# A change to a kernel

A Trainium2 kernel in raw Bass. Each change is traced through the code before it is run; then its result is given, and at the end why.

## The inputs

From the reference program:

~~~python
kernel_name = 'mk_xattn_ffn_d2_seqx_r4_0f9454'
~~~

The reference program's inputs, by name, type and shape:

~~~text
x: float32 [1, 2048, 256]
ctx_1024: float32 [1, 1601, 256]
L0_xattn_Wq: float32 [256, 128]
L0_xattn_Wk: float32 [256, 128]
L0_xattn_Wv: float32 [256, 128]
L0_xattn_Wo: float32 [128, 256]
L0_xattn_bo: float32 [256]
L0_xattn_Wfc: float32 [256, 256]
L0_xattn_ln_gamma: float32 [256]
L0_xattn_ln_beta: float32 [256]
L0_ffn_router_w: float32 [8, 256]
L0_ffn_expert_bias: float32 [8]
L0_ffn_w1: float32 [8, 512, 256]
L0_ffn_w3: float32 [8, 512, 256]
L0_ffn_w2: float32 [8, 256, 512]
L0_ffn_sw1: float32 [2, 512, 256]
L0_ffn_sw3: float32 [2, 512, 256]
L0_ffn_sw2: float32 [2, 256, 512]
L1_xattn_Wq_c: float32 [256, 256]
L1_xattn_bq_c: float32 [256]
L1_xattn_Wk_s: float32 [256, 256]
L1_xattn_bk_s: float32 [256]
L1_xattn_Wv_s: float32 [256, 256]
L1_xattn_bv_s: float32 [256]
L1_xattn_Wq_s: float32 [256, 256]
L1_xattn_bq_s: float32 [256]
L1_xattn_Wk_c: float32 [256, 256]
L1_xattn_bk_c: float32 [256]
L1_xattn_Wv_c: float32 [256, 256]
L1_xattn_bv_c: float32 [256]
L1_xattn_Wg: float32 [256, 512]
L1_xattn_bg: float32 [256]
L1_ffn_gate_W: float32 [8, 256]
L1_ffn_expert_W: float32 [8, 256, 256]
L1_ffn_out_W: float32 [256, 256]
~~~

## The kernel

This version passes the check below. Parts that the changes do not touch are left out, as marked.

~~~python
import concourse.bass as bass
from concourse import mybir
from contextlib import ExitStack
F32 = mybir.dt.float32
F32R = mybir.dt.float32r
I32 = mybir.dt.int32
ALU = mybir.AluOpType
ACT = mybir.ActivationFunctionType
AX = mybir.AxisListType.X
ds = bass.ds
P = 128
D = 256
DC = D // P
S = 2048
NT = S // P
C = 1601
NC = -(-C // P)
# ... lines 18 to 33 left out
def build(nc, A, out):
    top = ExitStack()
    with top:
# ... lines 37 to 40 left out
        banks = [top.enter_context(nc.psum_tensor(f"bank{i}", [P, 512], F32)) for i in range(0, 4)]
        wide = top.enter_context(nc.psum_tensor("wide", [P, 4 * 512], F32))
        X = sb(top, "X", [P, NT * D])
        ident = sb(top, "ident", [P, P])
        MV = sb(top, "MV", [P, 2 * NT])
        RSTD = sb(top, "RSTD", [P, NT])
        SHIFT = sb(top, "SHIFT", [P, NT])
# ... lines 48 to 50 left out
        GAMMA, BETA, BFC, BV_S, BV_C, BG = (rows[:, j * D:(j + 1) * D] for j in range(6))
        BIASE = rows[:, 6 * D:6 * D + E]
        cols = sb(top, "cols", [P, 16])
        BO, BQC, BKS, BQS, BKC = (cols[:, 2 * j:2 * j + 2] for j in range(5))
# ... lines 55 to 76 left out
        def start_loads(sp):
            for dst, dram, sem in waiting_loads:
                sp.dma_start(dst, dram.rearrange("(c p) n -> p c n", p=P)).then_inc(sem, 16)
# ... lines 80 to 86 left out
        def closing_expert(raw, w_hi, w_lo, XT_hi, XT_lo, w12, pos, rows_out, first_back, raw_loaded, fw_hi, fw_lo, kept_s):
            tag = "s1"
            NB, FC, TB = S // 512, F // P, 4
            with ExitStack() as ctx:
# ... lines 91 to 163 left out
                def _(act):
# ... lines 165 to 170 left out
                    def normalise(b):
                        act.wait_ge(inv, 4 * b + 4)
                        if b:
                            act.wait_ge(turned, 2 * b)
                        for t in range(TB):
                            i = b * TB + t
                            act.activation(xn[:, tile(t)], X[:, tile(i)], ACT.Identity, bias=SHIFT[:, i:i + 1],
                                           scale=RSTD[:, i:i + 1]).then_inc(normal, 1)
# ... lines 179 to 354 left out
        def experts(raw, w_hi, w_lo, XT_hi, XT_lo, Fx, LG, w12, pos, table):
# ... lines 356 to 392 left out
            with ExitStack() as outer:
# ... lines 394 to 436 left out
                with ExitStack() as ctx:
# ... lines 438 to 527 left out
                    def _(act):
# ... lines 529 to 534 left out
                        for b in range(NB):
                            for c in range(FC):
# ... lines 537 to 541 left out
                                if b == 0 and c == 1:
                                    act.activation(ones[:, :], ident[:, :], ACT.Identity, bias=1.0, scale=0.0).then_inc(whole, 1)
# ... lines 544 to 1043 left out
        def first_attention(Q_hi, Q_lo, scale, K_hi, K_lo, V_hi, V_lo, wof, router, wfc, Fx, XT_hi, XT_lo, LG, on_sync,
# ... lines 1045 to 1050 left out
            with ExitStack() as ctx:
# ... lines 1052 to 1074 left out
                ob, jb = banks[2], banks[3]
# ... lines 1076 to 1087 left out
                def real(j):
                    return 0 <= j < nq
# ... lines 1090 to 1223 left out
                def _(act):
# ... lines 1225 to 1235 left out
                    def finish(i):
                        act.wait_ge(pv_done, i + 1)
                        act.activation(sum_lo[:, :], ob[:, P:2 * P], ACT.Copy).then_inc(f_act, 1)
                    def normalise(j):
                        z = tokens(Fx, j)
                        act.wait_ge(inv1, 3 * j + 3)
                        act.activation(z, z, ACT.Identity, bias=SHIFT[:, j:j + 1], scale=RSTD[:, j:j + 1]).then_inc(normal1, 1)
# ... lines 1243 to 1343 left out
                def _(dve):
# ... lines 1345 to 1350 left out
                    def maximum(i, g):
                        dve.wait_ge(s_done, i * G + g + 1)
                        dve.reduce_max(part[:, g:g + 1], wide[:, 512 * g:512 * g + min(512, nk_cols - 512 * g)],
                                       AX).then_inc(chain, 1)
# ... lines 1355 to 1359 left out
                    def finish(i):
                        t = total[:, i:i + 1]
                        dve.wait_ge(exp_done, i + 1)
                        dve.tensor_tensor(t, rsum[:, 0, i:i + 1], rsum[:, 1, i:i + 1], ALU.add).then_inc(inv_done, 1)
                        dve.wait_ge(f_act, i + 1)
                        if i >= 2:
                            dve.wait_ge(cx_split, i - 1)
                        dve.tensor_tensor(cx[:, i % 2, :], ob[:, 0:P], sum_lo[:, :], ALU.add).then_inc(summed, 1)
                        dve.wait_ge(inv_done, 2 * i + 1)
                        dve.reciprocal(RI[:, i:i + 1], t).then_inc(inv_done, 1)
# ... lines 1370 to 1386 left out
                    def keep_logits(j):
                        dve.wait_ge(logits_done, j + 1)
                        dve.tensor_tensor(LG[:, j, :], jb[:, 0:E], BIASE, ALU.add).then_inc(half_kept, 1)
                        dve.wait_ge(half_kept, j + 1)
                        dve.tensor_tensor(LG[:, j, :], jb[:, E:2 * E], LG[:, j, :], ALU.add).then_inc(kept, 1)
# ... lines 1392 to 1514 left out
        def cross_phase(raw, raw_loaded, folded_dram, fw_hi, fw_lo, K_hi, K_lo, scores_f, kept_s, kept_c):
# ... lines 1516 to 1520 left out
            SG, CG = 6, 8
            GROUPS = [(2 * g, 2 if g < SG - 1 else 3) for g in range(SG)] + [(2 * q, 2) for q in range(CG)]
            NG = SG + CG
# ... lines 1524 to 1536 left out
            group_of = [g for g in range(NG) for _ in range(count[g])]
            NBLK = first[NG]
            NSB = first[SG]
# ... lines 1540 to 1544 left out
            def closes(n):
                return n + 1 == first[group_of[n] + 1]
# ... lines 1547 to 1549 left out
            behind = [[] for _ in range(NBLK)]
# ... lines 1551 to 1558 left out
            for g in range(SG + 2, NG):
                for b in range(count[g]):
                    behind[first[g - 1] + b - 4].append(first[g] + b)
            scored_at = {m: n for n in range(NBLK) for m in behind[n]}
# ... lines 1563 to 1568 left out
            def reached(n, ahead):
                m = 0
                while m < NBLK and m <= n + ahead and open_from(group_of[m]) <= n:
# ... lines 1572 to 1578 stand in the diff
                pt = sb(ctx, "pt", [P, 3, 2, 512], F32R)
                top = sb(ctx, "top", [P, 4])
                inverse_sum = sb(ctx, "inverse_sum", [P, 4])
                t_s = sb(ctx, "t_s", [P, NT])
                t_c = sb(ctx, "t_c", [P, NC])
                rt_raw = sb(ctx, "rt_raw", [P, DC * E])
                row_i = sb(ctx, "row_i", [P, NC], I32)
                row_f = sb(ctx, "row_f", [P, NC])
# ... lines 1587 to 1609 left out
                inter, c2s, dif, gl = (raw[:, o:o + 512].rearrange("p (k n) -> p k n", k=2)
# ... lines 1611 to 1668 left out
                (unit_done, unit_high, unit_low) = sems(ctx, "unit_done unit_high unit_low")
# ... lines 1670 to 1680 left out
                (between, copied, mixed, turned, in_high, in_low, gated, biased, squashed, moved, stat, inv, normal, x_turned,
                 x_high, x_low, first_done, first_kept, soft, soft_exped, second_done, added, out_done, stored) = sems(
                    ctx, "between copied mixed turned in_high in_low gated biased squashed moved stat inv normal x_turned "
# ... lines 1684 to 1686 left out
                mb = banks[3]
                turning = [wide[:, 1024:1536], wide[:, 1536:2048]]
                LAST = NT - 1
                def jb(i):
# ... lines 1691 to 1698 stand in the diff
                NKS = len(KS)
# ... lines 1700 to 1707 stand in the diff
                    return slice((3 * 4 + 2 * h) * P, (3 * 4 + 2 * h + 2) * P)
# ... lines 1709 to 1725 left out
                def real(i):
                    return 0 <= i < NT
                @blk.sync
                def _(sp):
# ... lines 1730 to 1741 left out
                    sp.wait_ge(low_done, NSB)
                    for i in range(3):
                        token_back(i)
                    sp.wait_ge(finished, NC)
# ... lines 1746 to 1753 left out
                def _(pe):
                    pe.sem_inc(unit_done, 2)
                    def unit(u):
                        kind, b, h = UNITS[u]
                        if u >= 3:
                            pe.wait_ge(unit_low, u - 2)
                        bank = unit_bank(u)
                        if kind == "v":
                            x = slice(b * P, (b + 1) * P)
                            for c in range(DC):
                                m = mm3(pe, bank[:, 0:D + 2], XT_hi[:, c, x], XT_lo[:, c, x], wv[0][:, c, :], wv[1][:, c, :],
                                        c == 0, c == DC - 1)
                        else:
                            x, y = slice(b * 512, (b + 1) * 512), slice(h * P, (h + 1) * P)
                            for c in range(DC):
                                m = mm3(pe, bank[:, :], wk[0][:, c, y], wk[1][:, c, y], XT_hi[:, c, x], XT_lo[:, c, x],
                                        c == 0, c == DC - 1)
                        m.then_inc(unit_done, 1)
# ... lines 1772 to 1778 left out
                    def key_unit(j):
                        b, h = KS[j]
                        u, n = NU + j, ks_width[b]
                        pe.wait_ge(unit_low, u - 1)
# ... lines 1783 to 1787 left out
                        m.then_inc(unit_done, 1)
                    def value_unit(i):
                        u = NV + i
                        pe.wait_ge(unit_low, u - 1)
                        if i < 0:
# ... lines 1793 to 1797 left out
                            m.then_inc(unit_done, 1)
# ... lines 1799 to 1803 left out
                        m.then_inc(unit_done, 1)
                    def score(n):
                        g = group_of[n]
                        w, x = width(g), slice(GROUPS[g][0] * P, GROUPS[g][0] * P + width(g))
                        q_hi, q_lo = (XT_hi, XT_lo) if in_cross(g) else (CT_hi, CT_lo)
                        if n >= 2:
                            pe.wait_ge(evacuated, n - 1)
# ... lines 1811 to 1817 stand in the diff
                                m = mm3(pe, score_bank[n % 2][:, j * w:(j + 1) * w], K_hi[:, c, y], K_lo[:, c, y], q_hi[:, c, x], q_lo[:, c, x],
                                        j == 0 and c == 0, k == keys_of(n)[-1] and c == DC - 1)
                        m.then_inc(scored, 1)
                    def max_turn(g):
                        pe.wait_ge(folded, g + 1)
                        if g:
                            pe.wait_ge(lowered, first[g])
                        for t in range(GROUPS[g][1]):
                            n = chunk(g, t)
                            m = pe.transpose(mb[0:n, t * P:(t + 1) * P], mx[:, t * P:t * P + n], ident[:, :])
# ... lines 1828 to 1834 left out
                    def weighted(n):
# ... lines 1836 to 1838 left out
                        if n == 0:
                            pe.wait_ge(unit_low, NU)
                        elif g == SG:
                            pe.wait_ge(unit_low, NV + min(NC, keys_of(n)[-1] + 1))
                        hi, lo = pt[:, n % 3, 0, :], pt[:, n % 3, 1, :]
                        for t in range(GROUPS[g][1]):
                            if opens(n) and g:
                                pe.wait_ge(finished, tiles_before[g - 1] + min(t + 1, GROUPS[g - 1][1]))
                            dst = weighted_bank[t][0:chunk(g, t), :]
                            for j, k in enumerate(keys_of(n)):
                                x = slice(j * w + t * P, j * w + t * P + chunk(g, t))
                                pe.matmul(dst[:, 0:D + 2], hi[:, x], v_hi(k), start=opens(n) and j == 0, stop=False)
                                pe.matmul(dst[:, 0:D], hi[:, x], v_lo(k), start=False, stop=False)
                                m = pe.matmul(dst[:, 0:D + 2], lo[:, x], v_hi(k), start=False, stop=closes(n) and k == keys_of(n)[-1])
                            if closes(n) and t + 1 < GROUPS[g][1]:
                                m.then_inc(summed, 1)
                        m.then_inc(weighted_done, 1)
# ... lines 1856 to 1868 stand in the diff
                            m = pe.matmul(two(dst), t, CT_lo[:, :, x], start=False, stop=r == touching[i][-1])
                        m.then_inc(between, 1)
# ... lines 1871 to 1876 stand in the diff
                                                 ident[:, :])
                        m.then_inc(turned, 1)
                    def gate(i):
# ... lines 1880 to 1882 left out
                        for c in range(2 * DC):
                            m = mm3(pe, jb(i)[:, 0:D], gin_hi[:, c, :], gin_lo[:, c, :], g_hi[:, c, :], g_lo[:, c, :],
                                    c == 0, c == 2 * DC - 1)
                        m.then_inc(gated, 1)
                    def x_turn(i):
                        pe.wait_ge(normal, i + 1)
                        if i == 1:
                            pe.wait_ge(finished, NC)
                        elif 1 < i < LAST:
                            pe.wait_ge(out_done, i - 1)
                        for c in range(DC):
                            m = pe.transpose(xb(i)[:, c * P:(c + 1) * P], xn[:, c * P:(c + 1) * P], ident[:, :])
                        m.then_inc(x_turned, 1)
                    def first_products(i):
                        if i == 0:
                            pe.wait_ge(late_low, 4)
                        pe.wait_ge(x_low, i + 1)
                        x_hi, x_lo = xt(i)
                        for c in range(DC):
                            m = mm3(pe, xb(i)[:, 0:D + E], x_hi[:, c, :], x_lo[:, c, :], ewa[0][:, c, :], ewa[1][:, c, :],
                                    c == 0, c == DC - 1)
                        m.then_inc(first_done, 1)
                    def second_product(i):
                        pe.wait_ge(first_kept, i + 1)
                        x_hi, x_lo = xt(i)
                        for c in range(DC):
                            m = mm3(pe, xb(i)[:, 0:D], x_hi[:, c, :], x_lo[:, c, :], ewb[0][:, c, :], ewb[1][:, c, :],
                                    c == 0, c == DC - 1)
                        m.then_inc(second_done, 1)
# ... lines 1912 to 1952 stand in the diff
                    score(9)
# ... lines 1954 to 1957 left out
                    for n in range(NBLK):
# ... lines 1959 to 1962 left out
                        for m in behind[n]:
# ... lines 1964 to 1968 left out
                        closing_step(b, u, v)
                        for g in range(1, NG):
                            if max_step(g) == n:
                                max_turn(g)
# ... lines 1973 to 1978 stand in the diff
                    turn(LAST)
                    first_products(LAST - 2)
                    second_product(LAST - 2)
                    gate(LAST)
                    x_turn(LAST - 1)
                    first_products(LAST - 1)
                    x_turn(LAST)
                    second_product(LAST - 1)
                    first_products(LAST)
                    second_product(LAST)
                @blk.scalar
                def _(act):
                    def unit(u):
                        kind, b, h = UNITS[u]
                        act.wait_ge(unit_done, u + 1)
                        bank = unit_bank(u)
                        if kind == "k":
                            act.activation(K_hi[:, h, b * 512:(b + 1) * 512], bank[:, :], ACT.Identity,
# ... lines 1997 to 2005 stand in the diff
                    def token_high(h):
# ... lines 2007 to 2009 left out
                    def fold_weight(k):
# ... lines 2011 to 2017 stand in the diff
                            act.activation(wq[0][:, :, D:D + 2], BQC.unsqueeze(2).to_broadcast([P, DC, 2]), ACT.Copy)
                            m = act.activation(wq[0][:, :, 0:D], src, ACT.Copy)
                        else:
                            act.wait_ge(unit_done, NU)
# ... lines 2022 to 2029 left out
                    def key_unit(j):
                        b, h = KS[j]
                        n = ks_width[b]
                        act.wait_ge(unit_done, NU + j + 1)
                        act.activation(K_hi[:, h, b * 512:b * 512 + n], unit_bank(NU + j)[:, 0:n], ACT.Identity,
                                       bias=kept_c[:, 2 * h:2 * h + 1]).then_inc(unit_high, 1)
                    def value_unit(i):
                        u = NV + i
                        act.wait_ge(unit_done, u + 1)
                        if i < 0:
                            act.activation(t_c[:, EARLY[0]:NC], unit_bank(u)[:, 0:2 * len(EARLY):2], ACT.Identity,
                                           bias=kept_c[:, 4:5]).then_inc(unit_high, 1)
# ... lines 2042 to 2044 left out
                    def evacuate(n):
# ... lines 2046 to 2056 left out
                        if n < first[1]:
                            act.wait_ge(unit_low, 1 + max(UNITS.index(("v", k, 0)) for k in keys_of(n)))
                        if g == SG + 2:
                            act.wait_ge(rows_split, NC)
                        if g == SG:
                            act.wait_ge(unit_low, NV + sum(k not in EARLY for k in range(keys_of(n)[-1] + 1)))
                        for j, k in enumerate(keys_of(n)):
                            m = act.activation(place(n)[:, j * w:(j + 1) * w], score_bank[n % 2][:, j * w:(j + 1) * w], ACT.Identity,
                                               bias=(t_c if in_cross(g) else t_s)[:, k:k + 1])
                        m.then_inc(evacuated, 1)
# ... lines 2067 to 2074 left out
                    def exponent(n):
                        act.wait_ge(lowered, n + 1)
                        act.activation(place(n), place(n), ACT.Exp, scale=scale).then_inc(exped, 1)
                    def high(n):
# ... lines 2079 to 2082 left out
                        act.activation(pt[:, n % 3, 0, 0:width(group_of[n]) * len(keys_of(n))], src, ACT.Copy).then_inc(high_done, 1)
                    def keep_first(i):
                        act.wait_ge(first_done, i + 1)
                        if i >= 2:
                            act.wait_ge(added, i - 1)
                        act.activation(first_product[:, i % 2, :], xb(i)[:, 0:D + E], ACT.Copy).then_inc(first_kept, 1)
                    def x_split(i):
                        act.wait_ge(x_turned, i + 1)
                        if i >= 2:
                            act.wait_ge(second_done, i - 1)
                        act.activation(xt(i)[0], two(xb(i)[:, 0:D]), ACT.Copy).then_inc(x_high, 1)
                    def soft_exponent(i):
                        act.wait_ge(soft, 8 * i + 2)
                        act.activation(ex3[:, i % 2, :], ex3[:, i % 2, :], ACT.Exp, accum_out=sm3[:, i % 2, 0:1]).then_inc(soft_exped, 1)
                    def gate_high(i):
# ... lines 2098 to 2100 left out
                        act.activation(gin_hi, jb(i)[:, :].rearrange("p (c n) -> p c n", c=2 * DC), ACT.Copy).then_inc(in_high, 1)
                    def squash(i):
                        act.wait_ge(biased, i + 1)
                        act.activation(gl[:, i % 2, :], gl[:, i % 2, :], ACT.Tanh, scale=0.5).then_inc(squashed, 1)
                    def copy(i):
                        act.wait_ge(between, i + 1)
                        if i == 0:
                            act.wait_ge(late_low, 3)
# ... lines 2109 to 2115 stand in the diff
                            act.wait_ge(x_turned, i)
                        act.activation(xn, token(i), ACT.Identity, bias=SHIFT[:, i:i + 1],
                                       scale=RSTD[:, i:i + 1]).then_inc(normal, 1)
                    act.activation(V_hi[:, :].rearrange("p (k n) -> p k n", n=D + 2)[:, :, D:D + 2],
# ... lines 2120 to 2135 stand in the diff
                    spread_max(0)
                    evacuate(9)
# ... lines 2138 to 2145 left out
                    exponent(2)
                    evacuate(12)
# ... lines 2148 to 2182 stand in the diff
                        if k == 0:
                            act.wait_ge(unit_done, NV + NC)
                            act.wait_ge(weighted_done, NSB)
                        act.wait_ge(finished, z)
                        act.activation(of_rows(CT_hi, a, z), rows_of(a, z), ACT.Copy).then_inc(rows_high, 1)
                    for n in range(NBLK):
                        b, u, v = post(n)
                        early_step(b, u, v)
# ... lines 2191 to 2200 stand in the diff
                            evacuate(m)
                        if n == 7:
# ... lines 2203 to 2205 left out
                        late_step(b, u, v)
# ... lines 2207 to 2209 left out
                        if NSB <= n < NSB + 4:
                            k = n - NSB
                            if k == 0:
                                act.wait_ge(rawg_loaded, 16)
                                act.wait_ge(rt_loaded, 16)
                                act.wait_ge(folded_loaded, 16)
# ... lines 2216 to 2221 stand in the diff
                    x_split(LAST - 2)
                    squash(LAST - 1)
                    keep_first(LAST - 2)
                    squash(LAST)
                    soft_exponent(LAST - 2)
                    normalise(LAST - 1)
                    x_split(LAST - 1)
                    normalise(LAST)
                    keep_first(LAST - 1)
                    soft_exponent(LAST - 1)
# ... lines 2232 to 2235 left out
                def _(pool):
                    four = slice(12, 16)
                    r, h = RSTD[:, four], SHIFT[:, four]
                    pool.iota(row_i[:, :], pattern=[[P, NC]], base=0, channel_multiplier=1).then_inc(row_known, 1)
# ... lines 2240 to 2242 left out
                    pool.tensor_scalar(no_key[:, :], row_f[:, NC - 1:NC], C - 0.5, -1.0e30, ALU.is_gt, ALU.mult).then_inc(row_known, 1)
# ... lines 2244 to 2256 left out
                    def tents_of(i):
# ... lines 2258 to 2270 left out
                        if i == 0:
                            pool.wait_ge(unit_done, NV + NC)
                            pool.wait_ge(weighted_done, NSB)
# ... lines 2274 to 2282 left out
                    def mix(i):
                        pool.wait_ge(copied, i + 1)
                        pool.wait_ge(finished, NC + i + 1)
# ... lines 2286 to 2289 left out
                        pool.tensor_tensor(token(i), token(i), inter[:, i % 2, :], ALU.add).then_inc(mixed, 1)
# ... lines 2291 to 2308 left out
                def _(dve):
                    def unit(u):
                        kind, b, h = UNITS[u]
                        bank = unit_bank(u)
                        dve.wait_ge(unit_high, u + 1)
                        if kind == "k":
                            s = slice(b * 512, (b + 1) * 512)
                            dve.scalar_tensor_tensor(out=K_lo[:, h, s], in0=bank[:, :], scalar=kept_s[:, 2 * h:2 * h + 1],
                                                     in1=K_hi[:, h, s].bitcast(F32), op0=ALU.add,
                                                     op1=ALU.subtract).then_inc(unit_low, 1)
                        else:
                            dve.tensor_tensor(v_lo(b), bank[:, 0:D], v_hi(b)[:, 0:D].bitcast(F32), ALU.subtract)
                            dve.tensor_scalar(t_s[:, b:b + 1], bank[:, D:D + 1], kept_s[:, 4:5], None, ALU.add).then_inc(unit_low, 1)
# ... lines 2322 to 2346 left out
                    def key_unit(j):
# ... lines 2348 to 2351 left out
                        dve.scalar_tensor_tensor(out=K_lo[:, h, s], in0=unit_bank(NU + j)[:, 0:n], scalar=kept_c[:, 2 * h:2 * h + 1],
                                                 in1=K_hi[:, h, s].bitcast(F32), op0=ALU.add,
                                                 op1=ALU.subtract).then_inc(unit_low, 1)
                    def value_unit(i):
# ... lines 2356 to 2358 left out
                        if i < 0:
                            dve.wait_ge(row_known, 3)
                            dve.tensor_tensor(t_c[:, NC - 1:NC], t_c[:, NC - 1:NC], no_key[:, :], ALU.add).then_inc(unit_low, 1)
# ... lines 2362 to 2365 left out
                        m.then_inc(unit_low, 1)
                    def maximum(n):
                        g = group_of[n]
                        w = width(g) * len(keys_of(n))
                        dve.wait_ge(evacuated, n + 1)
# ... lines 2371 to 2392 left out
                    def subtract(n):
# ... lines 2394 to 2397 left out
                        dve.tensor_tensor(x, x, mb[:, 0:w].unsqueeze(1).to_broadcast([P, k, w]), ALU.subtract).then_inc(lowered, 1)
# ... lines 2399 to 2403 left out
                    def finish(g, t):
# ... lines 2405 to 2413 left out
                        if in_cross(g):
# ... lines 2415 to 2419 left out
                            dst, bv = c2s[:, i % 2, :], BV_S
                        else:
# ... lines 2422 to 2424 left out
                            dst, bv = row(i), BV_C
                        dve.scalar_tensor_tensor(out=dst[0:n, :], in0=src[0:n, 0:D], scalar=one, in1=bv[0:n, :], op0=ALU.mult,
                                                 op1=ALU.add).then_inc(finished, 1)
                    def x_split(i):
                        dve.wait_ge(x_high, i + 1)
                        dve.tensor_tensor(xt(i)[1], two(xb(i)[:, 0:D]), xt(i)[0].bitcast(F32), ALU.subtract).then_inc(x_low, 1)
                    def gate_low(i):
                        dve.wait_ge(in_high, i + 1)
                        dve.tensor_tensor(gin_lo, jb(i)[:, :].rearrange("p (c n) -> p c n", c=2 * DC), gin_hi.bitcast(F32),
                                          ALU.subtract).then_inc(in_low, 1)
                    def bias(i):
                        dve.wait_ge(gated, i + 1)
                        if i >= 2:
                            dve.wait_ge(moved, 2 * i - 2)
                        dve.tensor_tensor(gl[:, i % 2, :], jb(i)[:, 0:D], BG, ALU.add).then_inc(biased, 1)
# ... lines 2440 to 2496 left out
                    for u in range(2):
                        unit(u)
                    for i in range(12, 16):
                        dve.bn_stats(out=stats[:, 6 * i:6 * i + 6], in_=X[:, tile(i)]).then_inc(stat3, 1)
# ... lines 2501 to 2515 stand in the diff
                    tops(0)
                    maximum(9)
                    fold_weight(1)
                    maximum(10)
# ... lines 2520 to 2525 left out
                    maximum(11)
                    subtract(3)
                    subtract(4)
                    maximum(12)
                    def soft_end(i):
                        for k in range(2, 8):
                            softly(i, k)
# ... lines 2533 to 2591 stand in the diff
                            key_unit(j)
                        for g in range(1, NG):
                            if max_step(g) == n:
                                tops(g)
                        if NSB <= n < NSB + 4:
                            hi, lo, src = late_weights[n - NSB]
                            dve.wait_ge(late_high, n - NSB + 1)
                            dve.tensor_tensor(lo, src, hi.bitcast(F32), ALU.subtract).then_inc(late_low, 1)
                    gate_low(LAST - 1)
                    move(LAST - 2, 0)
# ... lines 2602 to 2607 stand in the diff
                    add(LAST - 3, 0)
# ... lines 2609 to 2613 left out
                    x_split(LAST - 2)
                    bias(LAST)
# ... lines 2616 to 2634 left out
        with ExitStack() as ph:
# ... lines 2636 to 2660 left out
            with ExitStack() as ctx:
# ... lines 2662 to 2675 left out
                (stat, inv, normal_even, normal_odd, turned, t_high, t_low, unit_done, unit_high, unit_low) = sems(
# ... lines 2677 to 2681 left out
                UNITS = [("k", 0), ("v", 0), ("k", 1), ("v", 1), ("f", 0), ("k", 2), ("v", 2), ("q", 0), ("q", 1), ("q", 2), ("q", 3),
# ... lines 2683 to 2748 left out
                def _(act):
# ... lines 2750 to 2752 left out
                    def normalise(g):
                        act.wait_ge(inv, 4 * g + 4)
                        if g >= 2:
                            act.wait_ge(turned, g - 1)
                        for q in (1, 3):
                            i = 4 * g + q
                            act.activation(xn[:, g % 2, q * D:(q + 1) * D], X[:, i * D:(i + 1) * D], ACT.Identity,
                                           bias=SHIFT[:, i:i + 1], scale=RSTD[:, i:i + 1]).then_inc(normal_odd, 1)
# ... lines 2761 to 2768 left out
                    def high(u):
                        src, hi, _ = unit_parts(u)
                        act.wait_ge(unit_done, u + 1)
                        act.activation(hi, src, ACT.Copy).then_inc(unit_high, 1)
                    def second_weights():
                        act.wait_ge(ldo, 16 * 5)
                        act.wait_ge(ident_known, 1)
                        for c in range(DC):
                            act.activation(raw[:, nw + c * P:nw + (c + 1) * P], ident[:, :], ACT.Identity,
                                           bias=BO[:, c:c + 1], scale=0.0).then_inc(bo_spread, 1)
# ... lines 2779 to 2852 left out
                def _(dve):
# ... lines 2854 to 2860 left out
                    def normalise(g):
                        dve.wait_ge(inv, 4 * g + 2)
                        dve.wait_ge(stat, 8 * g + 8)
                        if g >= 2:
                            dve.wait_ge(turned, g - 1)
                        for q in (0, 2):
                            i = 4 * g + q
                            dve.tensor_scalar(xn[:, g % 2, q * D:(q + 1) * D], X[:, i * D:(i + 1) * D], MV[:, 2 * i:2 * i + 1],
                                              RSTD[:, i:i + 1], ALU.subtract, ALU.mult).then_inc(normal_even, 1)
# ... lines 2870 to 2873 left out
                    def low(u):
# ... lines 2875 to 2878 left out
                        dve.tensor_tensor(lo, src, hi.bitcast(F32), ALU.subtract).then_inc(unit_low, 1)
# ... lines 2880 to 2917 left out
                def _(pe):
# ... lines 2919 to 2928 left out
                    def unit(u):
                        kind, b = UNITS[u]
                        bank = bank_of(u)
                        if u >= 4:
                            pe.wait_ge(unit_low, u - 3)
# ... lines 2934 to 2968 left out
                        m.then_inc(unit_done, 1)
# ... lines 2970 to 3000 left out
                    pe.wait_ge(unit_low, 8)
# ... lines 3002 to 3045 left out
~~~

## The check

Each version is built for the chip and then run in the instruction-level simulator with its race detector on. The run must end, and the outputs must be finite and agree with the reference within bounds. A version can fail by a data race, a semaphore race, a deadlock, NaN or inf, wrong values, a read of memory that it has not written, or a refusal by the build. The simulator fills memory that was never written with NaN and refuses most reads of bytes that still belong to an earlier tile.

## Change 1, to the kernel above

~~~diff
--- before.py
+++ after.py
@@ -1572,7 +1572,8 @@
                     m += 1
                 return m
             sub_end = [reached(n, 5 if n < first[SG - 1] else 4) for n in range(-1, NBLK)]
-            high_end = [reached(n, 2) for n in range(-1, NBLK)]
+            exp_end = [sub_end[0]] + sub_end[0:NBLK]
+            high_end = [min(reached(n, 2), e) for n, e in zip(range(-1, NBLK), exp_end)]
             with ExitStack() as ctx:
                 V_hi = sb(ctx, "V1_hi", [P, NT * (D + 2)], F32R)
                 V_lo = sb(ctx, "V1_lo", [P, NT * D], F32R)
@@ -1691,8 +1692,8 @@
                     return score_bank[0] if i == LAST else banks[0]
                 def xb(i):
                     return score_bank[1] if i == LAST else banks[1 + i % 2]
-                UNITS = ([("k", b, h) for b in range(3) for h in range(DC)] + [("v", i, 0) for i in range(6)]
-                         + [("k", 3, h) for h in range(DC)] + [("v", i, 0) for i in range(6, NT)])
+                UNITS = ([("k", b, h) for b in range(3) for h in range(DC)] + [("v", i, 0) for i in range(8)]
+                         + [("k", 3, h) for h in range(DC)] + [("v", i, 0) for i in range(8, NT)])
                 NU = len(UNITS)
                 KS = [(b, h) for b in range(4) for h in range(DC)]
                 ks_width = [min(512, CP - 512 * b) for b in range(4)]
@@ -1700,8 +1701,8 @@
                 EARLY = range(10, NC)
                 NV = NU + NKS + 1
                 blk = ctx.enter_context(nc.Block())
-                def late_values(b):
-                    return range(14 + 2 * b, 16 + 2 * b) if b < 4 else range(17 + b, 18 + b) if 4 < b < 7 else range(0)
+                def late_units(b):
+                    return range(14 + 2 * b, 16 + 2 * b) if b < 5 else range(0)
                 def unit_bank(u):
                     return banks[u % 3] if u < NU else banks[u % 2]
                 def token_half(h):
@@ -1811,7 +1812,7 @@
                         if in_cross(g):
                             pe.wait_ge(unit_low, NU + NKS if n >= NSB + 6 else NU + min(NKS, 2 + 2 * ((n - NSB) // 2)))
                         else:
-                            pe.wait_ge(unit_low, 14)
+                            pe.wait_ge(unit_low, 6 if n < 6 else 16)
                         for j, k in enumerate(keys_of(n)):
                             y = slice(k * P, (k + 1) * P)
                             for c in range(DC):
@@ -1856,13 +1857,11 @@
                     def interpolate(i):
                         pe.wait_ge(tent_done, i + 1)
                         pe.wait_ge(rows_split, touching[i][-1] + 1)
-                        dst = jb(i)[:, 0:D]
+                        dst = mb[:, D:2 * D]
                         if i == 0:
-                            pe.wait_ge(unit_low, NV + NC)
-                        elif i == LAST:
-                            pe.wait_ge(evacuated, NBLK)
+                            pe.wait_ge(lowered, NSB)
                         else:
-                            pe.wait_ge(biased, i)
+                            pe.wait_ge(copied, i)
                         for n, r in enumerate(touching[i]):
                             t, x = tent(i)[:, n * P:(n + 1) * P], slice(r * P, (r + 1) * P)
                             pe.matmul(two(dst), t, CT_hi[:, :, x], start=n == 0, stop=False)
@@ -1871,6 +1870,12 @@
                     def turn(i):
                         pe.wait_ge(finished, NC + i + 1)
                         pe.wait_ge(copied, i + 1)
+                        if i == 0:
+                            pe.wait_ge(unit_low, NV + NC)
+                        elif i == LAST:
+                            pe.wait_ge(evacuated, NBLK)
+                        else:
+                            pe.wait_ge(biased, i)
                         for t, src in enumerate((c2s, inter)):
                             for c in range(DC):
                                 m = pe.transpose(jb(i)[:, t * D + c * P:t * D + (c + 1) * P], src[:, i % 2, c * P:(c + 1) * P],
@@ -1912,41 +1917,40 @@
                     def closing_step(b, u, v):
                         if b == 0 and real(u):
                             turn(u)
-                        if b == 1 and real(v - 2):
-                            x_turn(v - 2)
+                        if b == 0 and real(u - 2):
+                            second_product(u - 2)
                         if b == 1 and real(u):
                             gate(u)
+                        if b == 1 and real(v):
+                            interpolate(v)
                         if b == 2 and real(v - 2):
+                            x_turn(v - 2)
+                        if b == 3 and real(v - 2):
                             first_products(v - 2)
-                        if b == 2 and real(v):
-                            interpolate(v)
-                        if b == 3 and real(v - 2):
-                            second_product(v - 2)
                         if b == 3 and real(v):
                             turn(v)
-                        if b == 4 and real(u):
-                            x_turn(u)
+                        if b == 4 and real(v - 2):
+                            second_product(v - 2)
                         if b == 4 and real(v):
                             gate(v)
+                        if b == 4 and real(u + 2):
+                            interpolate(u + 2)
                         if b == 5 and real(u):
+                            x_turn(u)
+                        if b == 6 and real(u):
                             first_products(u)
-                        if b == 5 and real(u + 2):
-                            interpolate(u + 2)
-                        if b == 6 and real(u):
-                            second_product(u)
-                    for u in range(2, 6):
+                    for u in range(2, 9):
                         unit(u)
                     turn_tokens(0)
-                    unit(6)
+                    unit(9)
+                    unit(10)
                     turn_tokens(1)
-                    for u in range(7, 12):
+                    for u in range(11, 14):
                         unit(u)
                     pe.wait_ge(t_low3, 2)
-                    unit(12)
-                    unit(13)
                     for b in range(count[0]):
                         score(b)
-                        for u in late_values(b):
+                        for u in late_units(b):
                             unit(u)
                     score(8)
                     max_turn(0)
@@ -1973,6 +1977,7 @@
                             if spread_step(g) == n:
                                 spread_turn(g)
                     turn(LAST - 1)
+                    second_product(LAST - 3)
                     interpolate(LAST)
                     x_turn(LAST - 2)
                     gate(LAST - 1)
@@ -1997,9 +2002,9 @@
                                            bias=kept_s[:, 2 * h:2 * h + 1]).then_inc(unit_high, 1)
                         else:
                             act.activation(v_hi(b)[:, 0:D], bank[:, 0:D], ACT.Copy).then_inc(unit_high, 1)
-                    def normalise_last():
+                    def normalise_last(h):
                         act.wait_ge(inv3, 4)
-                        for t in range(4):
+                        for t in range(2 * h, 2 * h + 2):
                             i = 12 + t
                             act.activation(xn3[:, tile(t)], X[:, tile(i)], ACT.Identity, bias=SHIFT[:, i:i + 1],
                                            scale=RSTD[:, i:i + 1]).then_inc(normal3, 1)
@@ -2011,7 +2016,7 @@
                         act.wait_ge(raw_loaded[3 + k], 16)
                         src = two(raw[:, (3 + k) * 512:(4 + k) * 512])
                         if k == 0:
-                            act.wait_ge(unit_done, 14)
+                            act.wait_ge(unit_done, 16)
                             m = act.activation(wk[0], src, ACT.Copy)
                         elif k == 1:
                             act.activation(bk[0], BKS.unsqueeze(2).to_broadcast([P, DC, 2]), ACT.Copy)
@@ -2109,7 +2114,7 @@
                         if i >= 2:
                             act.wait_ge(mixed, i - 1)
                             act.wait_ge(turned, i - 1)
-                        act.activation(inter[:, i % 2, :], jb(i)[:, 0:D], ACT.Copy).then_inc(copied, 1)
+                        act.activation(inter[:, i % 2, :], mb[:, D:2 * D], ACT.Copy).then_inc(copied, 1)
                     def normalise(i):
                         act.wait_ge(inv, 3 * i + 3)
                         if i:
@@ -2120,16 +2125,20 @@
                                    ident[:, 0:2 * NT].rearrange("p (k n) -> p k n", n=2), ACT.Identity, bias=1.0, scale=0.0)
                     for u in range(4):
                         unit(u)
-                    normalise_last()
-                    for u in range(4, 7):
+                    normalise_last(0)
+                    unit(4)
+                    normalise_last(1)
+                    for u in range(5, 9):
                         unit(u)
                     token_high(0)
+                    unit(9)
+                    unit(10)
                     token_high(1)
-                    for u in range(7, 14):
+                    for u in range(11, 14):
                         unit(u)
                     for b in range(count[0]):
                         evacuate(b)
-                        for u in late_values(b):
+                        for u in late_units(b):
                             unit(u)
                     evacuate(8)
                     fold_weight(0)
@@ -2148,35 +2157,36 @@
                     exponent(3)
                     exponent(4)
                     def early_step(b, u, v):
+                        if b == 0 and real(u - 2):
+                            keep_first(u - 2)
                         if b == 1 and real(u):
                             gate_high(u)
-                        if b == 1 and real(v - 2):
-                            normalise(v - 2)
-                        if b == 2 and real(v - 2):
+                        if b == 3 and real(v - 2):
                             x_split(v - 2)
-                        if b == 3 and real(u):
-                            squash(u)
-                        if b == 3 and real(v):
-                            copy(v)
-                        if b == 3 and real(v - 2):
+                        if b == 4 and real(v - 2):
                             keep_first(v - 2)
                         if b == 4 and real(v):
                             gate_high(v)
+                        if b == 6 and real(u):
+                            x_split(u)
+                    def middle_step(b, u, v):
+                        if b == 1 and real(v - 2):
+                            normalise(v - 2)
+                        if b == 2 and real(v):
+                            copy(v)
+                        if b == 2 and real(u):
+                            squash(u)
                         if b == 4 and real(u):
                             normalise(u)
-                        if b == 5 and real(u):
-                            x_split(u)
-                        if b == 6 and real(u + 2):
+                        if b == 5 and real(u + 2):
                             copy(u + 2)
-                        if b == 6 and real(u):
-                            keep_first(u)
-                        if b == 6 and real(v):
+                        if b == 5 and real(v):
                             squash(v)
                     def late_step(b, u, v):
-                        if b == 3 and real(v - 2):
+                        if b == 0 and real(u - 2):
+                            soft_exponent(u - 2)
+                        if b == 4 and real(v - 2):
                             soft_exponent(v - 2)
-                        if b == 6 and real(u):
-                            soft_exponent(u)
                     late_weights = ((g_hi, rawg), (wa_hi, two(EW[:, 0, :])), (ewb[0], two(EW[:, 1, :])), (rt_hi, two(rt_raw[:, :])))
                     def rows_to_high(k):
                         a, z = ROW_CHUNKS[k]
@@ -2191,10 +2201,11 @@
                         for k in ((0,), (1, 2), (3,))[n - NSB] if NSB <= n < NSB + 3 else ():
                             rows_to_high(k)
                         for m in range(n, n + 6):
-                            if sub_end[n] <= m < sub_end[n + 1]:
+                            if exp_end[n] <= m < exp_end[n + 1]:
                                 exponent(m)
                             if high_end[n] <= m < high_end[n + 1]:
                                 high(m)
+                        middle_step(b, u, v)
                         for j in value_units_behind(n):
                             value_unit(j)
                         for m in behind[n]:
@@ -2216,6 +2227,8 @@
                             hi, src = late_weights[k]
                             act.activation(hi, src, ACT.Copy).then_inc(late_high, 1)
                     gate_high(LAST - 1)
+                    keep_first(LAST - 3)
+                    soft_exponent(LAST - 3)
                     copy(LAST)
                     normalise(LAST - 2)
                     gate_high(LAST)
@@ -2501,15 +2514,17 @@
                     dve.wait_ge(stat3, 4)
                     for i in range(12, 16):
                         dve.bn_aggr(out=MV[:, 2 * i:2 * i + 2], in_=stats[:, 6 * i:6 * i + 6]).then_inc(stat3, 1)
-                    for u in range(2, 7):
+                    for u in range(2, 9):
                         unit(u)
                     token_low(0)
+                    unit(9)
+                    unit(10)
                     token_low(1)
-                    for u in range(7, 14):
+                    for u in range(11, 14):
                         unit(u)
                     for b in range(count[0]):
                         maximum(b)
-                        for u in late_values(b):
+                        for u in late_units(b):
                             unit(u)
                     maximum(8)
                     fold_weight(0)
@@ -2533,59 +2548,61 @@
                     def soft_start(i):
                         softly(i, 0)
                         softly(i, 1)
-                    def closing_step(b, u, v):
+                    def early_step(b, u, v):
+                        if b == 1 and real(u):
+                            gate_low(u)
+                        if b == 2 and real(u):
+                            bias(u)
+                        if b == 3 and real(v - 2):
+                            x_split(v - 2)
+                        if b == 4 and real(v):
+                            gate_low(v)
+                        if b == 5 and real(v):
+                            bias(v)
+                        if b == 6 and real(u):
+                            x_split(u)
+                    def late_step(b, u, v):
                         if b == 0 and real(v - 2):
                             move(v - 2, 0)
                             move(v - 2, 1)
                             statistics(v - 2, 0)
                             statistics(v - 2, 1)
                         if b == 0 and real(u - 2):
+                            soft_start(u - 2)
+                        if b == 1 and real(u - 2):
                             soft_end(u - 2)
-                        if b == 1 and real(u - 2):
+                        if b == 2 and real(u - 2):
                             add(u - 2, 0)
                             add(u - 2, 1)
-                        if b == 1 and real(u):
-                            gate_low(u)
-                        if b == 2 and real(u):
-                            bias(u)
-                        if b == 2 and real(v - 2):
-                            x_split(v - 2)
                         if b == 3 and real(u):
                             move(u, 0)
                             move(u, 1)
                             statistics(u, 0)
                             statistics(u, 1)
-                        if b == 3 and real(v - 2):
+                        if b == 4 and real(v - 2):
                             soft_start(v - 2)
-                        if b == 4 and real(v - 2):
+                        if b == 5 and real(v - 2):
                             soft_end(v - 2)
-                        if b == 4 and real(v):
-                            gate_low(v)
-                        if b == 5 and real(u):
-                            x_split(u)
-                        if b == 5 and real(v):
-                            bias(v)
-                        if b == 5 and real(v - 2):
+                        if b == 6 and real(v - 2):
                             add(v - 2, 0)
                             add(v - 2, 1)
-                        if b == 6 and real(u):
-                            soft_start(u)
                     late_weights = ((g_hi, g_lo, rawg), (wa_hi, wa_lo, two(EW[:, 0, :])), (*ewb, two(EW[:, 1, :])),
                                     (rt_hi, rt_lo, two(rt_raw[:, :])))
                     for n in range(NBLK):
                         b, u, v = post(n)
+                        if closes(n):
+                            for t in range(GROUPS[group_of[n]][1]):
+                                finish(group_of[n], t)
+                        early_step(b, u, v)
+                        for m in behind[n - 1] if n else ():
+                            maximum(m)
                         for m in range(sub_end[n], sub_end[n + 1]):
                             subtract(m)
                         for m in range(high_end[n], high_end[n + 1]):
                             low(m)
-                        closing_step(b, u, v)
-                        if closes(n):
-                            for t in range(GROUPS[group_of[n]][1]):
-                                finish(group_of[n], t)
+                        late_step(b, u, v)
                         for j in value_units_behind(n):
                             value_unit(j)
-                        for m in behind[n]:
-                            maximum(m)
                         if n == 7:
                             folded_weight()
                         for j in key_units_behind(n):
@@ -2602,6 +2619,7 @@
                     move(LAST - 2, 1)
                     statistics(LAST - 2, 0)
                     statistics(LAST - 2, 1)
+                    soft_start(LAST - 3)
                     soft_end(LAST - 3)
                     bias(LAST - 1)
                     gate_low(LAST)
~~~

### Trace

1. The hunks in order.
- `high_end` is now capped by the new `exp_end`, which is `sub_end` one trip later.
- `UNITS` now has values 0..7 before key block 3.
- `late_units` replaces `late_values`.
- The self `score` waits on `unit_low` 6 or 16.
- `interpolate` writes `mb[:, D:2 * D]` (banks[3]) and waits on `lowered`/`copied`; the `jb` waits move to `turn`.
- PE `closing_step`, the prologue and the tail are reordered.
- ACT: `normalise_last` is split, `fold_weight(0)` waits on 16, `copy` reads `mb`, and a `middle_step` is added.
- DVE: `early_step`/`late_step` are added, `finish` goes first, `maximum` runs one trip later, and the tail gains `soft_start`.

2. Unit numbers. Units 0..5 are keys b0..2, 6..13 are values 0..7, 14 and 15 are key b3, and 16..23 are values 8..15. NU stays 24. PE issues 2..8, 9, 10, 11..13, then `late_units(0..4)` gives 14..23. ACT issues 0..3, 4, 5..8, 9, 10, 11..13 and the late units; DVE runs the same set. Each unit occurs once, in the same order on all three.

3. Is K ready for `score`? Block n<6 holds keys 2n and 2n+1, at most 11, which lie in b0..2, so `unit_low` 6 covers them. Blocks 6 and 7 hold keys 12..15, and 16 covers units 14 and 15. Those units read tokens 12..15, and `pe.wait_ge(t_low3, 2)` precedes them. `fold_weight(0)` overwrites wk after `unit_done` 16. With `sem_inc(unit_done, 2)` counting units 0 and 1, that is exactly through unit 15. Closed.

4. Can `evacuate` hang? `1 + max(UNITS.index(...))` gives 8 for n=0, 14 for n=3, 18 for n=4 (units 16 and 17, in `late_units(1)`) and 24 for n=7 (units 22 and 23, in `late_units(4)`). Each is issued on PE, ACT and DVE before that trip. `normalise_last(0)` and `(1)` both come before `token_high(0)`, so `normal3` still reaches 4. No hang here.

5. Trip order. Self groups 0..4 have 8 blocks and group 5 has 16, so NSB is 56. Cross groups have 7 blocks, so NBLK is 112. The guards and the tails fit u being the even tile of the preceding cross group and v being u+1; `post` itself is left out. On PE, `first_products(u)` at b=6 precedes `second_product(u)` at the next b=0, whose `first_kept` comes from ACT's early b=0. Then `soft_start` is at b=0, `soft_end` at b=1 and `add` at b=2. Tile 12 finishes in the tails: `second_product(LAST - 3)`, `keep_first`, `soft_exponent` and `soft_start` are all there, once each.

6. Does `copied` cycle? `interpolate(v)` at b=1 waits for `copy(u)`, which ACT ran at b=5 of the previous group. `copy(v)` at b=2 waits for `turned` v-1, and `turn(u)` was at b=0. `interpolate(u+2)` at b=4 waits for `copy(v)`. No cycle. `turn(i)` waits for `biased` i, so jb is free when it is overwritten, and `turn(LAST)` takes `evacuated` NBLK.

7. `exp_end`: in trip n ACT runs exponents from `sub_end[n-1]` up to `sub_end[n]`, at most n+4, inside `range(n, n + 6)`. The lower edge needs each group opened by the trip before its first block; `open_from` is left out. The cap keeps `high(m)` from preceding its exponent. `maximum` now follows one trip after `behind`, while `tops(g)` stays at `max_step(g)`, also left out. Neither can be decided here.

8. The bytes of `interpolate`'s new target. `max_turn` writes `mb[0:n, t * P:...]`, columns 0..255 for two-tile groups and 0..383 for group 5. `subtract` reads `mb[:, 0:w]`, with w 256 or 322. The first interpolation waits for `lowered` 56, so the 384-wide use is over; afterwards w = 256 = D. The byte ranges are disjoint. The next tile's write waits on `copied`, so the half's own reuse is ordered too.

9. But is the bank ordered? mb is one 2 KiB bank, and `subtract` on DVE reads all partitions of it. The Trainium skill's PSUM page states that a TensorE write and a VectorE access to one bank and quadrant at once collide even at disjoint columns, and that the guard must be by bank rather than address. So which wait separates `interpolate` from `subtract`? Its waits are `tent_done`, `rows_split`, then `lowered` NSB (i=0) or `copied` i. `lowered` NSB covers only self blocks. `copied` is ACT's count and says nothing of DVE's reads.

10. A middle trip, cross group with first block f, b=1. `reached(n, 4)` lets DVE subtract up to block n+4, so unless `open_from` holds it back there is about one block per trip, around f+5 here, reading `mb[:, 0:256]`. DVE runs `gate_low(u)` early in b=1 and goes straight on to `subtract`. PE runs `gate(u)` and, right after it, `interpolate(v)`. DVE's next wait on PE's gate is `bias(u)` at b=2, after that subtract. PE's knowledge of DVE comes through `low`, about two trips old. So neither `subtract` before `interpolate(v)` nor the reverse is enforced. The matmuls write banks[3] while DVE may be reading it.

11. The second pair: `copy` on ACT reads `mb[:, D:2 * D]` after `between`, beside DVE's `subtract` of the same bank. The same page counts ScalarE and VectorE reads together as a collision. Nothing orders these either. In the old version interpolation used `jb`, banks[0], whose users form a chain through `between`, `copied`, `turned`, `in_low`, `gated` and `biased`; the new placement leaves that chain.

12. Accumulation in mb: `interpolate` has start on its first matmul, and PE issues the whole chain without a transpose between. The cleared bits leave data in columns 0..255 intact for `subtract`. Values are therefore safe apart from the collision.

13. `finish` first on DVE at b=6: `weighted(n)` for the closing block needs `low(n)`, issued about two trips earlier under `reached(n, 2)`. c2s reuse follows `turn(u)` at b=0 and `turn(v)` at b=3. x_turn's `out_done` i-1 is met by the adds at b=2 and at the previous b=6. These close.

14. Weighing. Units, K readiness, `copied` and the tile order hold. The hidden `max_step` and `open_from` leave a small chance of a hang. The fault the printed lines show is the shared bank: PE's interpolation into `mb[:, D:2 * D]` against DVE's `mb[:, 0:w]`, with no wait between them, recurring through the cross groups. The bytes are disjoint, so a checker that looks only at bytes would let it through. The forecast is a PSUM bank conflict reported as a data race.

Verdict before the run: it fails with a data race (chance of passing: 38 in 100).

### Result

The version failed with a data race.

~~~text
PsumBankConflict: PSUM bank conflict (core 0): PE WRITE(bank3) and the earlier DVE READ(bank3) both use PSUM bank 3, partitions 0-31, and nothing orders them: the earlier instruction is DVE instruction #1246 and engine PE is only synchronized with DVE instructions through #1244.
Prior Instruction I-14321 : DVE TensorReduce wait:S[signal52]>=8 out=[dt.float32@top_set:[[4, 128], [1, 2]]] in=[dt.float32@bank3_set:[[512, 128], [128, 2], [1, 128]]] op=AluOpType.max axis=AxisListType.X  update:S[signal53]++1
Current Instruction I-9669 :  PE Matmult wait:S[signal56]>=56 out=[dt.float32@bank3_set+256:[[512, 128], [1, 256]]] in=[dt.float32r@CT_hi_set:[[3328, 128], [1664, 2], [1, 128]], dt.float32r@V1_hi_set+3354:[[4128, 128], [1, 128]]] start_tensor_calc=True stop_tensor_calc=False tile_size=(128, 128) tile_position=(0, 0) 
~~~

## Trying a fix

Step 9 found the fault: bank 3. `wait:S[signal56]>=56` with `bank3_set+256` is `interpolate(0)` behind `lowered` NSB. Its partner is a TensorReduce, likely in `tops`, rather than `subtract`. A repair must return interpolation to `jb`, with its `biased` wait, and shift the trips that wait affects.

~~~diff
--- before.py
+++ after.py
@@ -1858,9 +1858,11 @@
                         pe.wait_ge(tent_done, i + 1)
                         pe.wait_ge(rows_split, touching[i][-1] + 1)
-                        dst = mb[:, D:2 * D]
+                        dst = jb(i)[:, 0:D]
                         if i == 0:
-                            pe.wait_ge(lowered, NSB)
+                            pe.wait_ge(unit_low, NV + NC)
+                        elif i == LAST:
+                            pe.wait_ge(evacuated, NBLK)
                         else:
-                            pe.wait_ge(copied, i)
+                            pe.wait_ge(biased, i)
                         for n, r in enumerate(touching[i]):
                             t, x = tent(i)[:, n * P:(n + 1) * P], slice(r * P, (r + 1) * P)
@@ -1871,10 +1873,4 @@
                         pe.wait_ge(finished, NC + i + 1)
                         pe.wait_ge(copied, i + 1)
-                        if i == 0:
-                            pe.wait_ge(unit_low, NV + NC)
-                        elif i == LAST:
-                            pe.wait_ge(evacuated, NBLK)
-                        else:
-                            pe.wait_ge(biased, i)
                         for t, src in enumerate((c2s, inter)):
                             for c in range(DC):
@@ -1922,5 +1918,5 @@
                         if b == 1 and real(u):
                             gate(u)
-                        if b == 1 and real(v):
+                        if b == 2 and real(v):
                             interpolate(v)
                         if b == 2 and real(v - 2):
@@ -1934,5 +1930,5 @@
                         if b == 4 and real(v):
                             gate(v)
-                        if b == 4 and real(u + 2):
+                        if b == 5 and real(u + 2):
                             interpolate(u + 2)
                         if b == 5 and real(u):
@@ -2115,5 +2111,5 @@
                             act.wait_ge(mixed, i - 1)
                             act.wait_ge(turned, i - 1)
-                        act.activation(inter[:, i % 2, :], mb[:, D:2 * D], ACT.Copy).then_inc(copied, 1)
+                        act.activation(inter[:, i % 2, :], jb(i)[:, 0:D], ACT.Copy).then_inc(copied, 1)
                     def normalise(i):
                         act.wait_ge(inv, 3 * i + 3)
@@ -2168,4 +2164,6 @@
                         if b == 4 and real(v):
                             gate_high(v)
+                        if b == 6 and real(u + 2):
+                            copy(u + 2)
                         if b == 6 and real(u):
                             x_split(u)
@@ -2179,6 +2177,4 @@
                         if b == 4 and real(u):
                             normalise(u)
-                        if b == 5 and real(u + 2):
-                            copy(u + 2)
                         if b == 5 and real(v):
                             squash(v)
~~~

`interpolate` and `copy` leave bank 3, and the chain `biased`, `between`, `copied`, `turned` orders `jb` again. Interpolation moves to b=2 and b=5, where DVE's early `bias` of the same trip precedes it, so no cycle shows. The copy of u+2 moves to b=6, ahead of no value unit that it needs. The later `maximum` against the hidden `max_step` and the reordered tails remain the risk; a second fault could surface there. Chance of passing: 68 in 100.

The patched version passed the check.

The run confirms that leaving bank 3 removes the conflict; the patched version was not run on a chip. The patch cures the fault. It gives up the bank 3 target and starting interpolation a trip earlier, at b=1 and b=4. "A repair must return interpolation to `jb`" is false: waits ordering both sides of bank 3 could also serve. `tops` was guessed from left-out lines. No run tested the trip moves alone.

## Why change 1 failed

PSUM is guarded between engines by bank and quadrant, so disjoint columns accessed by another engine need a wait too. Before the change, `interpolate` wrote `jb(i)`. For tiles 1 to 14 that is banks[0], where `biased` i shows that DVE's last read for the previous tile is over. Tile 0 waited for the last value unit, and LAST, in score_bank[0], for `evacuated` NBLK.

On a chip the run would be harmed if the two overlap: the Trainium skill's PSUM page says a TensorE write and a VectorE access to one bank and quadrant collide even at disjoint columns. That page supplies the rule; the message shows the checker applying it.

The trace in hindsight. The forecast was right. Step 9 decided it: `lowered` NSB "covers only self blocks". Steps 8 to 10 named only `subtract` as the DVE reader, while the reported reader is a reduction; step 10 took a middle trip, where the same order is missing.

Step 10, "goes straight on to `subtract`", is false: `maximum(m)` for `behind[n - 1]` comes between. Its "about two trips old" is false too: `gate(u)`, issued just before `interpolate(v)`, needs the `gin_lo` that DVE's `gate_low(u)` writes in the same trip. Step 9's claim that `copied` "says nothing of DVE's reads" is also false: ACT's `exponent` of earlier blocks, which waits on `lowered`, comes before `copy`, so `copied` carries the older subtracts. Neither count reaches the DVE reads issued after them, so the missing order stands. Step 11, "used `jb`, banks[0]", is false for LAST, where `jb` is score_bank[0].

Step 11's second pair, `copy` against `subtract`, was not reported; in the patched version `copy` reads `jb(i)`, so it is gone. Steps 5, 7, 10 and 13 rested partly on left-out `post`, `open_from`, `max_step` and `weighted` lines. The pass shows no hang from the hidden steps with the later `maximum` and the reordered tails in place. The failing run settles that the checker works by bank.

To carry over. When a change moves a matmul output into the unused columns of a PSUM bank, list every access by another engine to that bank in the quadrants written, reductions included, and check that some wait orders each of them against the matmul, since disjoint columns do not prevent a bank collision.
